# A change to a kernel

A Trainium2 kernel in raw Bass. Each change is traced through the code before it is run; then its result is given, and at the end why.

## The inputs

The reference program's inputs, by name, type and shape:

~~~text
L0_attn_a_hidden_states: float32 [2, 2048, 256]
L0_attn_a_Wq: float32 [256, 256]
L0_attn_a_Wk: float32 [256, 256]
L0_attn_a_Wv: float32 [256, 256]
L0_attn_a_Wc: float32 [256, 256]
L0_attn_a_terrace_mix: float32 [64]
L0_attn_a_index_decays: float32 [16, 64]
L0_attn_a_mega_decays: float32 [16]
L0_attn_b_w_gate: float32 [256, 4]
L0_attn_b_w_q: float32 [256, 128]
L0_attn_b_w_k: float32 [4, 256, 128]
L0_attn_b_w_v: float32 [4, 256, 256]
L0_attn_b_w_gk1: float32 [4, 256, 16]
L0_attn_b_w_gk2: float32 [4, 16, 128]
L0_attn_b_b_gk: float32 [4, 128]
L0_attn_b_w_ks: float32 [256, 128]
L0_attn_b_w_vs: float32 [256, 256]
L0_attn_b_w_gk1s: float32 [256, 16]
L0_attn_b_w_gk2s: float32 [16, 128]
L0_attn_b_b_gks: float32 [128]
L0_attn_b_w_g: float32 [256, 256]
L0_attn_b_w_o: float32 [256, 256]
L0_attn_b_norm_w: float32 [64]
L0_ffn_gate_w: float32 [16, 256]
L0_ffn_w_gate: float32 [16, 256, 128]
L0_ffn_w_up: float32 [16, 256, 128]
L0_ffn_w_down: float32 [16, 128, 256]
L0_ffn_ws_gate: float32 [256, 128]
L0_ffn_ws_up: float32 [256, 128]
L0_ffn_ws_down: float32 [128, 256]
~~~

## The kernel

This version passes the check below. Parts that the changes do not touch are left out, as marked.

~~~python
import numpy as np
import concourse.bass as bass
from concourse import mybir
from contextlib import ExitStack
F32 = mybir.dt.float32
BF16 = mybir.dt.bfloat16
U32 = mybir.dt.uint32
ALU = mybir.AluOpType
ACT = mybir.ActivationFunctionType
AX = mybir.AxisListType
ds = bass.ds
P = 128
# ... lines 13 to 17 left out
H, DH, SEG = 16, 16, 64
R = L // SEG
# ... lines 20 to 22 left out
CW = 512
# ... lines 24 to 28 left out
class Mem:
# ... lines 30 to 33 left out
    def sb(self, name, shape, dt=F32):
        return self.ctx.enter_context(self.nc.sbuf_tensor(self.tag + name, shape, dt))
    def ps(self, name, shape, dt=F32):
        return self.ctx.enter_context(self.nc.psum_tensor(self.tag + name, shape, dt))
# ... lines 38 to 48 left out
def make_identity(pool, ident, made):
    pool.memset(ident[:, :], 0.0).then_inc(made, 1)
    pool.wait_ge(made, 1)
    pool.affine_select(out=ident[:, :], in_=ident[:, :], compare_op=ALU.not_equal, fill=1.0, base=0,
                       pattern=[[-1, P]], channel_multiplier=1).then_inc(made, 1)
def phase_project(nc, x, wq, wk, wv, q_parts, k_parts, q_full, k_tok, v_tok, terrace_mix, index_decays, mega_decays,
                  tw, eid, decay, stream, sq, sk, kh, vh, vs,
                  ident, identb, mask):
    with ExitStack() as ctx:
# ... lines 58 to 63 left out
        TW = SEG + P
# ... lines 65 to 97 left out
        def _(sp):
# ... lines 99 to 108 left out
            for u in range(2):
                sp.dma_start(tmix[u * SEG:(u + 1) * SEG, :], terrace_mix).then_inc(cin, 16)
                sp.dma_start(dec[u * SEG:(u + 1) * SEG, :], index_decays).then_inc(cin, 16)
            sp.dma_start(lam_raw[:, :], mega_decays.to_broadcast([R, H])).then_inc(cin, 16)
            for n in range(NS):
# ... lines 114 to 123 left out
                if n == NSB + 2:
# ... lines 125 to 131 left out
                    sp.dma_start(vs[0:SEG, 0, EV:NT * EV], v_tok[0, SEG:P, 0:(NT - 1) * EV]).then_inc(head_in, 16)
                    sp.dma_start(vs[SEG:P, 0, :], v_tok[0, 0:SEG, :]).then_inc(head_in, 16)
# ... lines 134 to 162 left out
        def _(pool):
            pool.memset(eps[:, :], LN_EPS).then_inc(made, 1)
            pool.memset(ident[:, :], 0.0).then_inc(made, 1)
            pool.wait_ge(made, 2)
            pool.affine_select(out=ident[:, :], in_=ident[:, :], compare_op=ALU.not_equal, fill=1.0, base=0,
# ... lines 168 to 172 left out
            pool.affine_select(out=mask32[:, :], in_=mask32[:, :], compare_op=ALU.is_ge, fill=MASKED, base=SEG,
                               pattern=[[-1, TW]], channel_multiplier=1).then_inc(made, 1)
            pool.wait_ge(made, 5)
            pool.memset(mask32[SEG:P, 0:SEG], MASKED).then_inc(made, 1)
            pool.wait_ge(made, 6)
            pool.tensor_copy(identb[:, :], ident[:, :]).then_inc(made, 1)
# ... lines 179 to 183 left out
            pool.memset(mask[:, 1, 0:SEG], MASKED).then_inc(made, 1)
# ... lines 185 to 200 left out
        def _(dve):
# ... lines 202 to 251 left out
            nc.vector.tensor_scalar(lam[:, :], lam_raw[:, :], float(SEG), float(np.log(2.0)), ALU.mult,
# ... lines 253 to 255 left out
        def _(act):
# ... lines 257 to 316 left out
            for u in range(2):
                nc.scalar.activation(eid[u * SEG:(u + 1) * SEG, :, u], dec[u * SEG:(u + 1) * SEG, :],
# ... lines 319 to 323 left out
        def _(pe):
            pe.wait_ge(made, 3)
            def turn(n):
# ... lines 327 to 329 left out
                for k in range(KC):
                    for t in range(G):
                        ins = nc.tensor.transpose(p_T[k][:, t * P:(t + 1) * P], hn[:, t, k * P:(k + 1) * P], ident[:, :])
# ... lines 333 to 350 left out
            def turn_keys(n, i):
# ... lines 352 to 354 left out
                for t in range(2):
                    at = (2 * i + t) * P
                    for half in range(2):
                        ins = nc.tensor.transpose(p_k[i][:, t, half * P:(half + 1) * P],
                                                  full[:, n % 2, 2 + half, at:at + P], ident[:, :])
# ... lines 360 to 373 left out
NQ = 4
# ... lines 375 to 377 left out
def phase_attend(nc, q_parts, k_parts, k_tok, v_tok, tw, eid, decay, sq, sk, kh, vh, vs, ident, identb, mask, Y, kv_dram, x, q_full, wc, kvc,
                 q0, x0, wc_s, own, state, keep):
    with ExitStack() as ctx:
        m = Mem(nc, ctx, "at_")
        TW = SEG + P
# ... lines 383 to 388 left out
        STRIPS = [slice(x, x + R) for x in range(0, P, R)]
# ... lines 390 to 401 left out
        def unit(g, k):
            return g // NQ * UH + first[g % NQ] + k
        def unit_end(g):
            return unit(g, 0) + 1 + len(units[g % NQ])
# ... lines 406 to 408 left out
        Tt = m.sb("Tt", [P, NQ, NQ, TW])
# ... lines 410 to 413 left out
        half = m.sb("half", [P, NQ, P // 2])
# ... lines 415 to 423 left out
        M = m.ps("M", [P, CW])
# ... lines 425 to 428 left out
        s_S, s_mn, s_E = m.sem("S_written"), m.sem("minima"), m.sem("E_done")
# ... lines 430 to 433 left out
        s_TT, s_TTs, s_O, s_invt, s_Y = m.sem("TT"), m.sem("TTs"), m.sem("OT"), m.sem("inv_t"), m.sem("Y")
        s_P, s_pc, s_pT, s_pTs = m.sem("pcs_mm"), m.sem("pcs_copy"), m.sem("pcsT_mm"), m.sem("pcsT_copy")
        s_kvo, s_KV, s_kvr, s_K2 = m.sem("kvo"), m.sem("KV"), m.sem("kvr"), m.sem("K2")
        s_own, kvc_in, s_keep = m.sem("own"), m.sem("kvc_in"), m.sem("keep")
        s_den, s_kvn, ahead = m.sem("den"), m.sem("kvn"), m.sem("ahead")
# ... lines 439 to 441 left out
        def _(sp):
# ... lines 443 to 455 left out
            def load_kv(n):
# ... lines 457 to 459 left out
                sp.dma_start(vs[0:SEG, u, EV:NT * EV], v_tok[n, SEG:P, 0:(NT - 1) * EV]).then_inc(kv_in[u], 16)
                sp.dma_start(vs[SEG:P, u, :], v_tok[n, 0:SEG, :]).then_inc(kv_in[u], 16)
            load_qk(1)
            load_kv(1)
            for n in range(NHEAD):
# ... lines 465 to 470 left out
                sp.wait_ge(s_kvn, n + 1)
# ... lines 472 to 485 left out
        def _(pool):
# ... lines 487 to 490 left out
            pool.memset(vs[0:SEG, :, 0:EV], 0.0).then_inc(s_ready, 1)
# ... lines 492 to 519 left out
            def diag_sums(g):
                pool.wait_ge(s_E, unit(g, 0) + 1)
                w = P // 2
                pool.tensor_tensor(half[:, :, 0:w], Tt[:, g % NQ, :, SEG:SEG + w], Tt[:, g % NQ, :, SEG + w:TW], ALU.add
# ... lines 524 to 582 left out
        def _(act):
            act.wait_ge(s_ready, 1)
            def window_exps(g):
                q = g % NQ
                v = unit(g, 0)
# ... lines 588 to 590 left out
                for s in range(NQ):
                    at = s // 2 * CW + s % 2 * TW
                    ins = nc.scalar.activation(Tt[:, q, s, :], S[v % NS_B][:, at:at + TW], ACT.Exp,
                                               bias=mn[:, q, s, 0:1], scale=-1.0)
                ins.then_inc(s_E, 1)
            def exps(g, k):
                q = g % NQ
                v = unit(g, k)
                act.wait_ge(s_mn, v + 1)
                for i, (s, j, c0, w) in enumerate(units[q][k - 1]):
                    at = e_at[QUADS[q][s]] + c0
                    ins = nc.scalar.activation(E[:, at:at + w], S[v % NS_B][:, i * CW:i * CW + w], ACT.Exp,
                                               bias=mn[:, q, s, 1 + j:2 + j], scale=-1.0,
                                               accum_out=rs[:, q, s, 1 + j:2 + j])
                ins.then_inc(s_E, 1)
            def factors(g):
                act.wait_ge(s_diff, g + 1)
                nc.scalar.activation(f[:, g % NQ, :, :], diff[:, g % 2, :, :], ACT.Exp, scale=-1.0).then_inc(s_f, 1)
            def keep_pcs(n):
                act.wait_ge(s_P, (n + 1) * NQ)
                if n:
                    act.wait_ge(s_pT, n)
                nc.scalar.copy(pcs_s[:, :], pcs[:, :]).then_inc(s_pc, 1)
            def keep_pcsT(n):
                act.wait_ge(s_pT, n + 1)
                if n:
                    act.wait_ge(s_KV, n)
                nc.scalar.copy(pcsT[:, :], M[:, :]).then_inc(s_pTs, 1)
            def keep_kvr(n):
                act.wait_ge(s_KV, n + 1)
                if n:
                    act.wait_ge(s_K2, n)
                nc.scalar.copy(kvr[:, :], M[:, 0:KVW]).then_inc(s_kvr, 1)
            window_exps(0)
            for k in range(1, 1 + len(units[0])):
                exps(0, k)
            for g in range(NG):
                n, q = divmod(g, NQ)
                if g + 1 < NG:
                    window_exps(g + 1)
                    factors(g)
                    last = len(units[(g + 1) % NQ])
                    for k in range(1, 1 + last):
                        exps(g + 1, k)
                        if n and k == last and q == 0:
                            keep_pcs(n - 1)
                        if n and k == 4 and q == 1:
                            keep_pcsT(n - 1)
                        if n and k == last and q == 2:
                            keep_kvr(n - 1)
            factors(NG - 1)
            keep_pcs(NHEAD - 1)
            keep_pcsT(NHEAD - 1)
            keep_kvr(NHEAD - 1)
        @block.vector
        def _(dve):
            nc.vector.tensor_scalar(keep[:, :], tw[:, :], 1.0 / SCALE, -1.0 / SCALE, ALU.mult, ALU.add).then_inc(s_keep, 1)
            dve.wait_ge(s_ready, 1)
            def window_minima(g):
                v = unit(g, 0)
                dve.wait_ge(s_S, v + 1)
                nc.vector.tensor_reduce(
                    mn[:, g % NQ, :, 0].rearrange("p (b s) -> p b s", b=2),
                    S[v % NS_B][:, :].rearrange("p (b c) -> p b c", b=2)[:, :, 0:2 * TW].rearrange(
                        "p b (s c) -> p b s c", s=2), AX.X, ALU.min).then_inc(s_mn, 1)
            def minima(g, k):
                q = g % NQ
                v = unit(g, k)
                at = [s * KK + 1 + j for s, j, c0, w in units[q][k - 1]]
                w = units[q][k - 1][0][3]
                dve.wait_ge(s_S, v + 1)
                if len(at) == 1:
                    nc.vector.tensor_reduce(mn[:, q, :, :].rearrange("p s k -> p (s k)")[:, at[0]:at[0] + 1],
                                            S[v % NS_B][:, 0:w], AX.X, ALU.min).then_inc(s_mn, 1)
                else:
                    nc.vector.tensor_reduce(mn[:, q, :, :].rearrange("p s k -> p (s k)")[:, at[0]:at[1] + 1:at[1] - at[0]],
                                            S[v % NS_B][:, :].rearrange("p (i c) -> p i c", i=2)[:, :, 0:w], AX.X, ALU.min
                                            ).then_inc(s_mn, 1)
            def tops(g):
                q = g % NQ
                dve.wait_ge(s_mn, unit_end(g))
                nc.vector.tensor_reduce(top[:, g % 2, :], mn[:, q, :, :], AX.X, ALU.min).then_inc(s_top, 1)
            def inverses(g):
# ... lines 674 to 680 stand in the diff
            def outputs(g):
                n, q = divmod(g, NQ)
                b, h = divmod(n, H)
                o = M[:, 0:NQ * EV].rearrange("p (s e) -> p s e", s=NQ)
                dve.wait_ge(s_O, g + 1)
                nc.vector.reciprocal(inv_t[:, g % 2, :], o[:, :, DH]).then_inc(s_invt, 1)
                dve.wait_ge(s_invt, g + 1)
                for c in range(2):
                    ins = nc.vector.scalar_tensor_tensor(
                        Y[:, b * NT + c * 8 + q:b * NT + c * 8 + 8 - q:7 - 2 * q, h * DH:(h + 1) * DH], o[:, 2 * c:2 * c + 2, 0:DH], tw[:, 0:1],
                        inv_t[:, g % 2, 2 * c:2 * c + 2].unsqueeze(2).to_broadcast([P, 2, DH]), ALU.mult, ALU.mult)
                ins.then_inc(s_Y, 1)
            def normalise(n):
                u = n % 2
                dve.wait_ge(s_K2, n + 1)
                nc.vector.tensor_scalar(den[:, :], M[0:R, DH * DH:KVW], NOISE_EPS, None, ALU.add).then_inc(s_den, 1)
                dve.wait_ge(s_den, 2 * n + 1)
                nc.vector.reciprocal(rden[:, :], den[:, :]).then_inc(s_den, 1)
                dve.wait_ge(s_den, 2 * n + 2)
                if n >= 2:
                    dve.wait_ge(kv_out[u], n // 2 * 16)
                nc.vector.tensor_scalar(kvn[:, u, :], M[0:R, 0:DH * DH], rden[:, 0:1], None, ALU.mult).then_inc(s_kvn, 1)
            window_minima(0)
            for k in range(1, 1 + len(units[0])):
                minima(0, k)
            tops(0)
            for g in range(NG):
                n, q = divmod(g, NQ)
                if g + 1 == NG:
                    inverses(g)
                    keep_transposed(g)
                    outputs(g)
                    if n:
                        normalise(n - 1)
                    break
                window_minima(g + 1)
                for k in range(1, 1 + len(units[(g + 1) % NQ])):
                    minima(g + 1, k)
                    if k == 1:
                        keep_transposed(g)
                    if k == 3:
                        outputs(g)
                    if k == len(units[(g + 1) % NQ]):
                        inverses(g)
                    if n and k == 4 and q == 3:
                        normalise(n - 1)
                tops(g + 1)
            dve.wait_ge(s_keep, 1)
            normalise(NHEAD - 1)
        @block.tensor
        def _(pe):
            def window(g):
                n, q = divmod(g, NQ)
                u, v = n % 2, unit(g, 0)
                if q == 0 and n:
                    pe.wait_ge(qk_in[u], (n // 2 + u) * QK_LOADS)
                if v >= NS_B:
                    pe.wait_ge(s_E, v - NS_B + 1)
                for b in range(2):
                    for x in STRIPS:
                        nc.tensor.matmul(S[v % NS_B][x, b * CW:b * CW + 2 * TW], identb[:, x],
                                         mask[:, 1 if q == 0 and b == 0 else 0, :], start=True, stop=True)
                    for s in range(2 * b, 2 * b + 2):
                        t = QUADS[q][s]
                        lo = 0 if t else SEG
                        at = b * CW + s % 2 * TW
                        for x in STRIPS:
                            ins = nc.tensor.matmul(S[v % NS_B][x, at + lo:at + TW],
                                                   sq[:, u, t * P + x.start:t * P + x.stop],
                                                   sk[:, u, t * P - SEG + lo:(t + 1) * P], start=False, stop=True,
                                                   skip_group_check=True)
                ins.then_inc(s_S, 1)
            def scores(g, k):
                n, q = divmod(g, NQ)
                u, v = n % 2, unit(g, k)
                if v >= NS_B:
                    pe.wait_ge(s_E, v - NS_B + 1)
                for i, (s, j, c0, w) in enumerate(units[q][k - 1]):
                    t = QUADS[q][s]
                    for c in range(0, w, CW):
                        cw = min(CW, w - c)
                        at = i * CW + c
                        for x in STRIPS:
# ... lines 764 to 786 stand in the diff
                u = n % 2
                if q == 0 and n:
                    pe.wait_ge(kv_in[u], (n // 2 + u) * KV_LOADS)
                if g == 0:
                    pe.wait_ge(s_ready, 3)
                pe.wait_ge(s_TTs, g + 1)
                for s, t in enumerate(QUADS[q]):
                    for x in STRIPS:
                        v = vs if x.stop <= SEG else vh
                        ins = nc.tensor.matmul(M[x, s * EV:(s + 1) * EV], TTs[:, g % 2, s * P + x.start:s * P + x.stop],
                                               v[:, u, t * EV:(t + 1) * EV], start=True, stop=True)
                ins.then_inc(s_O, 1)
            touched = set()
            def add_to(j, cols, lhsT, rhs, n):
                ins = nc.tensor.matmul(pcs[j * R:(j + 1) * R, cols[0]:cols[1]].rearrange("p (b c) -> p b c", c=P),
                                       lhsT, rhs, start=(n, j) not in touched, stop=True, skip_group_check=True)
                touched.add((n, j))
                return ins
            def sums(g, s, parts):
                n, q = divmod(g, NQ)
                t = QUADS[q][s]
                if s == 0:
                    pe.wait_ge(s_c2, g + 1)
                    if q == 0 and n:
                        pe.wait_ge(s_pc, n)
                ins = None
                if 0 in parts:
                    ins = add_to(t % 4, (t // 4 * P, t // 4 * P + P), c2[:, g % 2, s, 0, PAD - 2 * t:PAD - 2 * t + R],
                                 Tt[:, q, s, SEG:TW].unsqueeze(1), n)
                for j, (c0, w) in enumerate(chunks(t)):
                    if j not in parts:
                        continue
                    for x in range(min(4, w // P)):
                        nb = (w // P - x + 3) // 4
                        at = e_at[t] + c0 + x * P
                        ins = add_to(x, (2 * j * P, (2 * j + nb) * P),
                                     c2[:, g % 2, s, 1 + j, PAD - 2 * t:PAD - 2 * t + R],
                                     E[:, at:at + nb * 4 * P].rearrange("p (b c) -> p b c", c=4 * P)[:, :, 0:P], n)
                if s == NQ - 1 and 1 in parts:
                    ins.then_inc(s_P, 1)
            def turn_pcs(n):
                pe.wait_ge(s_pc, n + 1)
                pe.wait_ge(s_Y, min(n * NQ + NQ + 2, NG))
                if n == NHEAD - 1:
                    pe.wait_ge(s_kvn, n)
                for j in range(4):
                    for x in STRIPS:
                        ins = nc.tensor.matmul(M[x, j * P:(j + 1) * P], pcs_s[:, j * P + x.start:j * P + x.stop], ident[:, :],
                                               start=True, stop=True)
                ins.then_inc(s_pT, 1)
            def products(n):
                pe.wait_ge(s_pTs, n + 1)
                pe.wait_ge(s_kvo, n + 1)
                pe.wait_ge(s_Y, min(n * NQ + NQ + 3, NG))
                for t in range(NT):
                    j = t % 4
                    ins = nc.tensor.matmul(M[j * R:(j + 1) * R, 0:KVW],
                                           pcsT[:, t // 4 * P + j * R:t // 4 * P + (j + 1) * R], kvo[:, t, :],
                                           start=(t < 4), stop=(t >= NT - 4))
                ins.then_inc(s_KV, 1)
            def decayed(n):
                pe.wait_ge(s_kvr, n + 1)
                pe.wait_ge(s_Y, min(n * NQ + NQ + 4, NG))
                nc.tensor.matmul(M[0:R, 0:KVW], decay[:, n % H, :], kvr[:, :], start=True, stop=True).then_inc(s_K2, 1)
            window(0)
            for k in range(1, 1 + len(units[0])):
                scores(0, k)
            def sums_of(g, s, parts):
                if g >= 0:
                    sums(g, s, parts)
            def next_scores(g, k):
                if g + 1 < NG and k <= len(units[(g + 1) % NQ]):
                    scores(g + 1, k)
            for g in range(NG):
                n, q = divmod(g, NQ)
# ... lines 862 to 869 stand in the diff
                next_scores(g, 3)
                values(g)
                sums_of(g - 1, 1, (0, 1))
                next_scores(g, 4)
                sums_of(g - 1, 2, (1,))
                sums_of(g - 1, 3, (0,))
                if n and q == 3:
                    decayed(n - 1)
                next_scores(g, 5)
                if n and q == 1:
                    turn_pcs(n - 1)
                if n and q == 2:
                    products(n - 1)
            sums(NG - 2, 3, (1,))
            for s in range(NQ):
                sums(NG - 1, s, (0, 1))
            turn_pcs(NHEAD - 1)
            products(NHEAD - 1)
            decayed(NHEAD - 1)
def phase_merge(nc, x, q_full, Y, kvc, q0, x0, wc_s, kv_dram, own, state, keep, hx, K):
    with ExitStack() as ctx:
        m = Mem(nc, ctx, "mg_")
        G = 2
        W = G * P
        NS = T // W
        SS = W // SEG
        LW = 2 * W
        ident = m.sb("ident", [P, P])
        kvc1 = m.sb("kvc1", [P, KC, R, DH])
        qs, x_s = m.sb("qT", [P, KC, T - LW]), m.sb("x", [P, (T - LW) // P, D])
        y = m.sb("y", [P, 2, G * D])
        yT = m.sb("yT", [P, 2, KC, W])
        lin = [m.ps(f"lin{u}", [P, G * D]) for u in range(2)]
        p_T = [m.ps(f"T{u}", [P, KC, W]) for u in range(2)]
        p_z = [m.ps(f"z{u}", [P, G * D]) for u in range(2)]
        NR = K * 4
        stats, mv = m.sb("stats", [P, NR, 6]), m.sb("mv", [P, NR, 2])
        varied, half, rstd, shift, nbias = (m.sb(k, [P, NR]) for k in ("varied", "half", "rstd", "shift", "nbias"))
        s_stat, s_var, s_rstd, s_hn = (m.sem(k) for k in ("stat", "var", "rstd", "hn"))
        made, kv_in = m.sem("made"), m.sem("kv_in")
        q_in, x_in = ([m.sem(f"{k}{c}") for c in range(NS // 2)] for k in ("q_in", "x_in"))
        s_state, s_lin, s_y, s_T, s_yT, s_zmm, s_z = (m.sem(k) for k in ("state", "lin", "y", "T", "yT", "zmm", "z"))
        block = ctx.enter_context(nc.Block())
        def queries(n, k, t, s):
            at = n * W + t * P + s * SEG
            return q0[:, k, at:at + SEG] if at < LW else qs[:, k, at - LW:at - LW + SEG]
        def residual(n):
            return x0[:, n * G:(n + 1) * G, :] if n < 2 else x_s[:, (n - 2) * G:(n - 1) * G, :]
        @block.sync
        def _(sp):
            for c in range(1, NS // 2):
                at = slice((c - 1) * LW, c * LW)
                sp.dma_start(qs[:, :, at], q_full[:, c * LW:(c + 1) * LW].rearrange("(k p) t -> p k t", k=KC)
                             ).then_inc(q_in[c], 16)
                sp.dma_start(x_s[:, (c - 1) * 2 * G:c * 2 * G, :], rows(x, c * LW, 2 * G)).then_inc(x_in[c], 16)
                if c == 1:
                    sp.dma_start(kvc1[:, :, :, :], kv_dram[H:2 * H, :, :, :].rearrange("(j h) d r e -> (h d) j r e", j=KC)
                                 ).then_inc(kv_in, 16)
        @block.gpsimd
        def _(pool):
            pool.memset(ident[:, :], 0.0).then_inc(made, 1)
            pool.wait_ge(made, 1)
            pool.affine_select(out=ident[:, :], in_=ident[:, :], compare_op=ALU.not_equal, fill=1.0, base=0,
                               pattern=[[-1, P]], channel_multiplier=1).then_inc(made, 1)
            pool.memset(half[:, :], -0.5).then_inc(made, 1)
            pool.wait_ge(made, 3)
            def scale_of(k):
                a, z = k * 4, (k + 1) * 4
                pool.wait_ge(s_var, z)
                pool.tensor_scalar(varied[:, a:z], mv[:, a:z, 1], LN_EPS, None, ALU.add).then_inc(s_rstd, 1)
                pool.wait_ge(s_rstd, 4 * k + 1)
                pool.tensor_tensor(rstd[:, a:z], varied[:, a:z], half[:, a:z], ALU.pow).then_inc(s_rstd, 1)
                pool.wait_ge(s_rstd, 4 * k + 2)
                pool.tensor_tensor(shift[:, a:z], mv[:, a:z, 0], rstd[:, a:z], ALU.mult).then_inc(s_rstd, 1)
                pool.wait_ge(s_rstd, 4 * k + 3)
                pool.tensor_scalar(nbias[:, a:z], shift[:, a:z], -1.0, None, ALU.mult).then_inc(s_rstd, 1)
            for n in range(2, NS):
                b, r0 = n * W // L, n * W % L // SEG
                if b and r0 == 0:
                    pool.wait_ge(kv_in, 16)
# ... lines 950 to 1005 left out
        def _(pe):
            def outputs(n):
# ... lines 1008 to 1012 left out
                for t in range(G):
                    for j in range(KC):
                        for s in range(2):
                            ins = nc.tensor.matmul(lin[n % 2][s * SEG:(s + 1) * SEG, t * D + j * P:t * D + (j + 1) * P],
# ... lines 1017 to 1020 left out
            def turn(n):
# ... lines 1022 to 1026 left out
                for k in range(KC):
                    for t in range(G):
                        ins = nc.tensor.transpose(p_T[n % 2][:, k, t * P:(t + 1) * P],
                                                  y[:, n % 2, t * D + k * P:t * D + (k + 1) * P], ident[:, :])
# ... lines 1031 to 1058 left out
def phase_moe(nc, acc, tw, gate, w_gu, w_down, xs, yb, memory_rows, x_out, tag, hx, K):
    with ExitStack() as ctx:
# ... lines 1061 to 1072 left out
        ident = m.sb("ident", [P, P])
# ... lines 1074 to 1086 left out
        varied, half = m.sb("varied", [P, NTT]), m.sb("half", [P, NTT])
# ... lines 1088 to 1100 left out
        tiles = m.sb("tiles", [P, 2, 2 * NE])
        before, step_at = m.sb("before", [P, NE]), m.sb("step_at", [P, NE])
# ... lines 1103 to 1116 left out
        bank = [m.ps(f"b{j}", [P, W]) for j in range(8)]
# ... lines 1118 to 1181 left out
        def _(pool):
            make_identity(pool, ident, made)
# ... lines 1184 to 1284 left out
        def _(dve):
# ... lines 1286 to 1380 left out
            nc.vector.tensor_scalar(spread[:, 0, :], ident[:, :], pe_j[:, 0:1], None, ALU.mult).then_inc(s_spread, 1)
# ... lines 1382 to 1385 left out
            nc.vector.tensor_scalar(spread[:, 1, :], ident[:, :], row_j[:, 0:1], None, ALU.mult).then_inc(s_spread, 1)
# ... lines 1387 to 1427 left out
        def _(pe):
            pe.wait_ge(made, 2)
            def turn(n):
# ... lines 1431 to 1434 left out
                for k in range(KC):
                    for t in range(G):
                        ins = nc.tensor.transpose(p_T[k][:, t * P:(t + 1) * P], hx[:, n * G + t, k * P:(k + 1) * P],
                                                  ident[:, :])
# ... lines 1439 to 1508 left out
            def turn_x(t):
# ... lines 1510 to 1512 left out
                for k in range(KC):
                    ins = nc.tensor.transpose(p_T[t % 2][:, k * P:(k + 1) * P], xg[:, t % NB, k * P:(k + 1) * P], ident[:, :])
# ... lines 1515 to 1523 left out
            def turn_h(t):
# ... lines 1525 to 1527 left out
                nc.tensor.transpose(bank[2 + t % 2][:, 0:P], hd[:, t % 2, :], ident[:, :]).then_inc(s_hT2, 1)
# ... lines 1529 to 1555 left out
def phase_route(nc, acc, tw_f, yb, w_gate, gx, hT_dram, tw_dram, weights, w_gk1t, w_gk2, w12):
    with ExitStack() as ctx:
# ... lines 1558 to 1564 left out
        ident = m.sb("ident", [P, P])
# ... lines 1566 to 1569 left out
        half = m.sb("half", [P, NTT])
# ... lines 1571 to 1639 left out
        def _(pool):
            make_identity(pool, ident, made)
# ... lines 1642 to 1805 left out
        def _(pe):
            pe.wait_ge(made, 14)
            def turn(n):
# ... lines 1809 to 1811 left out
                for k in range(KC):
                    for t in range(G):
                        ins = nc.tensor.transpose(p_T[k][:, t * P:(t + 1) * P], hx[:, first_tile(n) + t, k * P:(k + 1) * P],
                                                  ident[:, :])
# ... lines 1816 to 1861 left out
def phase_gla(nc, gx, hT_dram, wq, wk, wv, w12, bg, yb, o_dram, ident, later, won, wo, nw):
    with ExitStack() as ctx:
# ... lines 1864 to 1890 left out
        X, Y = m.sb("X", [P, 2, TOP + 1, UP]), m.sb("Y", [P, 2, TOP + 1, UP])
# ... lines 1892 to 1911 left out
        turned = [m.sem(f"turned{u}") for u in range(2)]
# ... lines 1913 to 1937 left out
        def _(sp):
# ... lines 1939 to 1946 left out
            def load_turned(a):
                if a >= 2:
                    sp.wait_ge(s_v, 2 * (a - 2) + 2)
                for k in range(KC):
                    for c in range(2):
                        sp.dma_start(hT[:, a % 2, k, 2 * c:2 * c + 2, :], hT_v[a // (B + 1), k, c]).then_inc(turned[a % 2], 16)
# ... lines 1953 to 1971 left out
        def _(pool):
            make_identity(pool, ident, made)
# ... lines 1974 to 2062 left out
        def _(act):
# ... lines 2064 to 2127 left out
            def keep_cross(i, p):
                q = 2 * i + p
                act.wait_ge(s_mask, 4 * q + 4)
                for x in range(P // BK):
                    k = slice(x * BK, x * BK + BH)
# ... lines 2133 to 2184 left out
        def _(dve):
# ... lines 2186 to 2267 left out
            def diagonals(i, p):
# ... lines 2269 to 2272 left out
                for x in range(P // BK):
                    k = slice(x * BK, (x + 1) * BK)
# ... lines 2275 to 2311 left out
        def _(pe):
# ... lines 2313 to 2317 left out
            def rows_T(a):
# ... lines 2319 to 2325 left out
                for j in range(2):
                    for k in range(KC):
                        for v in range(2):
                            ins = nc.tensor.transpose(GB[1 + j][:, (k * 2 + v) * P:(k * 2 + v + 1) * P],
                                                      hx[:, n % NH, 2 * j + v, k * P:(k + 1) * P], ident[:, :])
                    ins.then_inc(s_T, 1)
            def gate(a):
                if shared(a):
                    pe.wait_ge(turned[a % 2], (a // (B + 1) // 2 + 1) * 64)
# ... lines 2335 to 2367 left out
            def key_T(i):
# ... lines 2369 to 2372 left out
                for u in range(U):
                    ins = nc.tensor.transpose(O[:, u * P:(u + 1) * P], Y[:, i % 2, TOP, u * P:(u + 1) * P], ident[:, :])
                ins.then_inc(s_kT, 1)
            def product(i, l, u, h, out, keys, queries):
                r_h = slice(h * GK, (h + 1) * GK)
# ... lines 2378 to 2385 left out
            def scores_base(i, p):
# ... lines 2387 to 2392 left out
                for v in range(2):
                    for x in range(P // BK):
                        for h in range(GH):
                            k, u = slice(x * BK, (x + 1) * BK), 2 * p + v
                            product(i, BASE, u, h, base_at[k, h, v, :], x * BK, at(i, BASE, u, h, x * BK, (x + 1) * BK))
            def scores_half(i, p, s):
                l = LEVEL[s]
                carried(i, p, l - 1)
                for v in range(2):
                    for x in range(P // BK):
                        for h in range(GH):
                            k, u = slice(x * BK, (x + 1) * BK), 2 * p + v
# ... lines 2405 to 2441 left out
            def carry_out(i, p):
                pe.wait_ge(s_kE, i + 1)
                pe.wait_ge(s_y, 2 * i + p + 1)
                for v in range(2):
                    u = 2 * p + v
                    for h in range(GH):
                        r_h = slice(h * GK, (h + 1) * GK)
# ... lines 2449 to 2495 left out
def phase_final(nc, acc, hT_dram, o_dram, yb, ident, wg, won, tw, hT, hx):
    with ExitStack() as ctx:
# ... lines 2498 to 2502 left out
        half = m.sb("half", [P, G * GH])
# ... lines 2504 to 2652 left out
        def _(pe):
# ... lines 2654 to 2664 left out
            def turn(n):
# ... lines 2666 to 2668 left out
                for k in range(KC):
                    for t in range(G):
                        ins = nc.tensor.transpose(p_T[:, k, t * P:(t + 1) * P],
                                                  y[:, n % 2, t * D + k * P:t * D + (k + 1) * P], ident[:, :])
# ... lines 2673 to 2691 left out
def build(nc, a, ctx):
# ... lines 2693 to 2699 left out
    Y = whole(nc.sbuf_tensor("stream", [P, B * NT, D], F32))
    tw = whole(nc.sbuf_tensor("stream_tw", [P, NTT, TOPK], F32))
    with ExitStack() as shared:
# ... lines 2703 to 2710 left out
        ident = shared.enter_context(nc.sbuf_tensor("am_ident", [P, P], F32))
        identb = shared.enter_context(nc.sbuf_tensor("am_identb", [P, P], BF16))
        mask = shared.enter_context(nc.sbuf_tensor("am_mask", [P, 2, 2 * (SEG + P)], BF16))
        phase_project(nc, a["x"], a["a_wq"], a["a_wk"], a["a_wv"], q_parts, k_parts, q_full, k_tok, v_tok, a["a_mix"],
                      a["a_index_decays"], a["a_mega_decays"], gate_w, eid, decay, Y, sq, sk, kh, vh, vs, ident, identb, mask)
# ... lines 2716 to 2720 left out
        state = shared.enter_context(nc.sbuf_tensor("am_state", [P, 2, KC, 2 * P // SEG, HH, DH], F32))
        keep = shared.enter_context(nc.sbuf_tensor("am_keep", [P, 1], F32))
        phase_attend(nc, q_parts, k_parts, k_tok, v_tok, gate_w, eid, decay, sq, sk, kh, vh, vs, ident, identb, mask, Y,
# ... lines 2724 to 2730 left out
    with ExitStack() as shared:
        def tile(name, shape):
            return shared.enter_context(nc.sbuf_tensor("ready_" + name, shape, F32))
        ident, wg, won = tile("ident", [P, P]), tile("wg", [P, KC, D]), tile("won", [P, KC, D])
        wo, nw = tile("wo", [P, KC, D]), tile("nw", [P, 1])
        tw_b, hT = tile("tw_b", [P, NTT, TOPK]), tile("hT", [P, 2, KC, 4 * P])
        with ExitStack() as kept:
            def early(name, shape):
                return kept.enter_context(nc.sbuf_tensor("ready_" + name, shape, F32))
# ... lines 2740 to 2748 left out
            phase_gla(nc, gx, hT_dram, wq, wk, wv, w12, bg, yb, o_dram, ident, later, won, wo, nw)
        hx = tile("rows", [P, NTT, XW])
        phase_final(nc, Y, hT_dram, o_dram, yb, ident, wg, won, tw_b, hT, hx)
        phase_moe(nc, Y, tw, a["f_gate"], a["f_wgu"], a["f_wd"], xs, yb, None, a["out"], "m2_", hx, 1)
def kernel(**inputs):
# ... lines 2754 to 2762 left out
    arrays = {
# ... lines 2764 to 2768 left out
        "a_mix": a["terrace_mix"].reshape(SEG, 1),
# ... lines 2770 to 2797 left out
~~~

## The check

Each version is built for the chip and then run in the instruction-level simulator with its race detector on. The run must end, and the outputs must be finite and agree with the reference within bounds. A version can fail by a data race, a semaphore race, a deadlock, NaN or inf, wrong values, a read of memory that it has not written, or a refusal by the build. The simulator fills memory that was never written with NaN and refuses most reads of bytes that still belong to an earlier tile.

## Change 1, to the kernel above

~~~diff
--- before.py
+++ after.py
@@ -674,7 +674,7 @@
                 dve.wait_ge(s_tot, g + 1)
                 nc.vector.reciprocal(inv[:, g % 2, :], tot[:, g % 2, :]).then_inc(s_inv, 1)
             def keep_transposed(g):
-                dve.wait_ge(s_TT, g + 1)
+                dve.wait_ge(s_TT, 2 * g + 2)
                 if g >= 2:
                     dve.wait_ge(s_O, g - 1)
                 nc.vector.tensor_copy(TTs[:, g % 2, :], M[:, :]).then_inc(s_TTs, 1)
@@ -764,23 +764,24 @@
                             ins = nc.tensor.matmul(S[v % NS_B][x, at:at + cw], sq[:, u, t * P + x.start:t * P + x.stop],
                                                    sk[:, u, c0 + c:c0 + c + cw], start=True, stop=True)
                 ins.then_inc(s_S, 1)
-            def turned(g):
+            def turned(g, e):
                 q = g % NQ
-                pe.wait_ge(s_E, unit(g, 0) + 1)
-                if g:
-                    pe.wait_ge(s_Y, g)
-                if g >= NQ and q == 2:
-                    pe.wait_ge(s_pTs, g // NQ)
-                if g >= NQ and q == 3:
-                    pe.wait_ge(s_kvr, g // NQ)
-                if g >= 2 * NQ and q == 0:
-                    pe.wait_ge(s_kvn, g // NQ - 1)
+                if e:
+                    pe.wait_ge(s_TT, 2 * g + 1)
+                else:
+                    pe.wait_ge(s_E, unit(g, 0) + 1)
+                    if g:
+                        pe.wait_ge(s_Y, g)
+                    if g >= NQ and q == 2:
+                        pe.wait_ge(s_pTs, g // NQ)
+                    if g >= NQ and q == 3:
+                        pe.wait_ge(s_kvr, g // NQ)
+                    if g >= 2 * NQ and q == 0:
+                        pe.wait_ge(s_kvn, g // NQ - 1)
+                half = slice(e * SEG, (e + 1) * SEG)
                 for s in range(NQ):
-                    for e in range(2):
-                        for x in STRIPS:
-                            ins = nc.tensor.matmul(M[x, s * P + e * SEG:s * P + (e + 1) * SEG],
-                                                   Tt[:, q, s, e * SEG + x.start:e * SEG + x.stop],
-                                                   ident[:, e * SEG:(e + 1) * SEG], start=True, stop=True)
+                    ins = nc.tensor.transpose(M[:, s * P + e * SEG:s * P + (e + 1) * SEG],
+                                              Tt[half, q, s, e * SEG:e * SEG + P], ident[half, half])
                 ins.then_inc(s_TT, 1)
             def values(g):
                 n, q = divmod(g, NQ)
@@ -862,8 +863,9 @@
                 if g + 1 < NG:
                     window(g + 1)
                 sums_of(g - 2, 3, (1,))
+                turned(g, 0)
                 next_scores(g, 1)
-                turned(g)
+                turned(g, 1)
                 next_scores(g, 2)
                 sums_of(g - 1, 0, (0, 1))
                 sums_of(g - 1, 2, (0,))
~~~

### Trace

1. The hunks, in order.
 - Hunk 1: `keep_transposed` on VectorE now waits `s_TT` for `2 * g + 2` instead of `g + 1`. It reads PSUM tile `M` and writes `TTs`.
 - Hunk 2: `turned(g)` becomes `turned(g, e)`. Call e=0 keeps the old waits on `s_E`, `s_Y`, `s_pTs`, `s_kvr` and `s_kvn`. Call e=1 waits only `s_TT >= 2 * g + 1`. The 32-column matmuls become `transpose` on 64 partitions, and a local name `half` appears. Each call increments `s_TT` once.
 - Hunk 3: `turned(g, 0)` stands before `next_scores(g, 1)`, and `turned(g, 1)` stands where `turned(g)` stood.

2. Semaphore arithmetic. Group 0: e=0 brings `s_TT` to 1, e=1 waits 1 and brings it to 2, and VectorE waits 2. Group 5: values 11 and 12, waits 11 and 12. Last group NG-1: 2·NG-1 and 2·NG. All increments are on TensorE, whose matmuls complete in program order, so value 2g+1 can only mean the e=0 half of g and 2g+2 both halves. The counts close.

3. Does another wait on `s_TT` survive with the old count? The printed waits are only in `keep_transposed` and `turned`. Lines 588 to 590 of `window_exps`, and much of the Pool block, are left out. `Tt` has NQ slots, so `window_exps(g)` must follow the readers of group g-4, which include `sums` as well as `turned`. `s_P` rises once per group, on `sums(g, 3, (1,))`, which TensorE issues two iterations after `turned(g, 1)`, so a wait on it would cover both. Whether those lines use it is not printed. No printed line shows a stale count.

4. Values. The old matmul gave `M[i, s*P + e*SEG + j]` = `Tt[e*SEG + j, q, s, e*SEG + i]`, since column j of `ident[:, e*SEG:...]` selects partition e*64+j. The new input `Tt[half, q, s, e*SEG:e*SEG + P]` is [64, 128]. For e=1 it holds partitions 64..127 and columns 64..191, and TW = 192, so it is in bounds. `in.T @ identity` with `ident[half, half]`, a 64x64 identity block, gives [128, 64] with the same element at (i, j). For s=0..3 and e=0,1 the columns start at 0, 64, ..., 448, so all 512 columns and 128 partitions are written. `keep_transposed` reads `M[:, :]`, all of it fresh. The values agree.

5. Legality. Input and identity start at the same partition, 0 or 64, and the Trainium skill's TensorE page allows tile starts at 0/32/64/96. The contraction is 64 rows, the stationary width 128 and the moving width 64. The output starts at partition 0 with 64 fp32 columns inside one 2 KiB bank. `Tt` and `M` take the default F32, and `am_ident` is F32, so the transpose writes fp32 from fp32. `transpose` with a fp32 `ident` stands elsewhere, though on full 128x128 blocks; the smaller block satisfies the same formula `out = in.T @ identity`. The operands close.

6. PSUM row tiles. e=0 uses array rows 0..63 and e=1 rows 64..127, and both write the same quadrants of bank `M`. The skill's PSUM page says two writes from different row tiles of one tiling mode to one bank and quadrant collide. Are they ordered? `pe.wait_ge(s_TT, 2 * g + 1)` is met by the increment attached to the last e=0 transpose, on its completion; the three before it completed in order. Between the calls TensorE issues only `scores(g + 1, 1)`, into `S`. Next, `values(g)` writes `M` after `s_TTs >= g + 1`, hence after the VectorE copy, hence after 2g+2. No overlap remains.
 - `first_mm` style clearing: each transpose may clear the bank's bits, but nothing accumulates across these outputs, and data stays. Nothing is lost.

7. Earlier users of `M` before e=0, now one `scores` earlier.
 - `values(g-1)` was read by `outputs(g-1)`; `pe.wait_ge(s_Y, g)` covers it.
 - `turn_pcs` at q=1 was read by `keep_pcsT`; at q=2 `s_pTs >= n`.
 - `products` at q=2 was read by `keep_kvr`; at q=3 `s_kvr >= n`.
 - `decayed` at q=3 was read by `normalise`; at q=0 from g=8, `s_kvn >= g // NQ - 1`, that is 1 at g=8, after `normalise(0)`. At g=4 no `decayed` has run, so the missing wait harmlessly skips.
 All these waits sit in the e=0 branch, and e=1 inherits them by the `s_TT` wait. The hazards close.

8. Can the earlier position deadlock? At iteration g TensorE now blocks before `scores(g+1, 1)`, so each awaited event must not need those scores.
 - `s_Y >= g`: VectorE iteration g-1 calls `outputs(g-1)` after `minima(g, 3)`. Scores (g,1..5) were issued in TensorE iteration g-1, and `values(g-1)` too.
 - `s_E >= unit(g,0)+1`: `window_exps(g)` runs in ScalarE iteration g-1 and needs `window(g)`, issued in iteration g-1.
 - `s_pTs` at g=6 (n=1): `keep_pcsT(0)` follows `exps(6, 4)` in ScalarE iteration 5, needing `scores(6, 4)` and `turn_pcs(0)`, both issued in TensorE iteration 5.
 - `s_kvr` at g=7: `keep_kvr(0)` follows `exps(7, last)`, needing `scores(7, last)` and `products(0)`, issued in iteration 6.
 - `s_kvn` at g=8: `normalise(0)` runs in VectorE iteration 7 after `minima(8, 4)`, with `decayed(0)` issued in TensorE iteration 7.
 Before g=5, `keep_pcs(0)` needs `s_P >= 4`, from `sums(3, 3, (1,))` at the start of TensorE iteration 5. That stands ahead of `turned(5, 0)`, so ScalarE is not starved. None depends on scores of g+1.

9. VectorE then needs `minima(g+1, 1)` before `keep_transposed(g)`. TensorE issues `scores(g+1, 1)` and then `turned(g, 1)`, so the order matches. `turned(g, 1)` waits only on an earlier instruction of its own queue. In the last group `next_scores` does nothing, both halves issue back to back under the same wait, and VectorE goes through `inverses`, `keep_transposed` and `outputs`. No cycle appears.

10. The name `half`. The assignment makes `half` local to `turned`; `diag_sums` still uses the SBUF tile of `phase_attend`. There is no other printed call of `turned` with the old signature; `turned[a % 2]` in `phase_gla` is a separate list in another function. That closes by scope.

11. Reads of `Tt` by e=0 are earlier than before, yet behind `s_E >= unit(g, 0) + 1`, which the last `ins.then_inc(s_E, 1)` of `window_exps(g)` raises after four in-order activations. `ident` is written before this phase.

12. Weighing. The riskiest new access is the e=1 write from rows 64..127 into bank `M` just written from rows 0..63. `pe.wait_ge(s_TT, 2 * g + 1)` closes it. The residue is an unseen consumer of `s_TT` in left-out lines, and the smaller transpose shape at the builder. The printed lines point to a pass.

Verdict before the run: it passes the check (chance of passing: 86 in 100).

### Result

The version passed the check. It also gave the right result on a Trainium2 chip.

## Why change 1 passed

A near version failed with a data race:

~~~text
PsumBankConflict: PSUM bank conflict (core 0): PE WRITE(at_M) and the earlier PE WRITE(at_M) both use PSUM bank 7, partitions 0-31, and nothing orders them: the earlier instruction is PE instruction #348 and engine PE is only synchronized with PE instructions through #304. PSUM collision: two Tensor Engine matmuls from different row tiles (stationary operands at SBUF partitions 0 and 64, tiling mode 64x128) write the same PSUM bank quadrant (partitions 0-127 and 0-127) without ordering. The PE array runs different row tiles of one tiling mode concurrently; on trn2 this is NRT error 1004 (PSUM_COLLISION) at 4 or more fp32 columns per matmul and silently wrong sums at 1-2 columns.
[cut]
~~~

From that version to this one:

~~~diff
--- before.py
+++ after.py
@@ -675,5 +675,5 @@
                 nc.vector.reciprocal(inv[:, g % 2, :], tot[:, g % 2, :]).then_inc(s_inv, 1)
             def keep_transposed(g):
-                dve.wait_ge(s_TT, g + 1)
+                dve.wait_ge(s_TT, 2 * g + 2)
                 if g >= 2:
                     dve.wait_ge(s_O, g - 1)
@@ -765,20 +765,22 @@
                                                    sk[:, u, c0 + c:c0 + c + cw], start=True, stop=True)
                 ins.then_inc(s_S, 1)
-            def turned(g):
+            def turned(g, e):
                 q = g % NQ
-                pe.wait_ge(s_E, unit(g, 0) + 1)
-                if g:
-                    pe.wait_ge(s_Y, g)
-                if g >= NQ and q == 2:
-                    pe.wait_ge(s_pTs, g // NQ)
-                if g >= NQ and q == 3:
-                    pe.wait_ge(s_kvr, g // NQ)
-                if g >= 2 * NQ and q == 0:
-                    pe.wait_ge(s_kvn, g // NQ - 1)
-                for e in range(2):
-                    half = slice(e * SEG, (e + 1) * SEG)
-                    for s in range(NQ):
-                        ins = nc.tensor.transpose(M[:, s * P + e * SEG:s * P + (e + 1) * SEG],
-                                                  Tt[half, q, s, e * SEG:e * SEG + P], ident[half, half])
+                if e:
+                    pe.wait_ge(s_TT, 2 * g + 1)
+                else:
+                    pe.wait_ge(s_E, unit(g, 0) + 1)
+                    if g:
+                        pe.wait_ge(s_Y, g)
+                    if g >= NQ and q == 2:
+                        pe.wait_ge(s_pTs, g // NQ)
+                    if g >= NQ and q == 3:
+                        pe.wait_ge(s_kvr, g // NQ)
+                    if g >= 2 * NQ and q == 0:
+                        pe.wait_ge(s_kvn, g // NQ - 1)
+                half = slice(e * SEG, (e + 1) * SEG)
+                for s in range(NQ):
+                    ins = nc.tensor.transpose(M[:, s * P + e * SEG:s * P + (e + 1) * SEG],
+                                              Tt[half, q, s, e * SEG:e * SEG + P], ident[half, half])
                 ins.then_inc(s_TT, 1)
             def values(g):
@@ -862,6 +864,7 @@
                     window(g + 1)
                 sums_of(g - 2, 3, (1,))
+                turned(g, 0)
                 next_scores(g, 1)
-                turned(g)
+                turned(g, 1)
                 next_scores(g, 2)
                 sums_of(g - 1, 0, (0, 1))
~~~

The place most likely to break is PSUM tile `M`. The e=0 transposes read stationary operands from SBUF partitions 0 to 63, and the e=1 transposes from 64 to 127, so they are two row tiles, and both write all 128 partitions of one bank. The rule comes from the PSUM skill page and the message: different row tiles of one tiling mode must not write one bank quadrant unordered. Queue order is not enough, because the array runs row tiles concurrently.

`pe.wait_ge(s_TT, 2 * g + 1)` keeps it right. The increment that meets it is attached to the last e=0 transpose, and the tensor-engine page says matmuls complete in program order, so all four are done.

The near version issued the same eight transposes under `for e in range(2):` with no wait between halves and one increment per group. Its message names that pair: PE writes of `at_M`, operands at partitions 0 and 64, mode 64x128, with PE instruction #348 unordered and PE synchronized only through #304.

The kernel before the change was protected otherwise: each of its matmuls contracted over all 128 partitions of `Tt` and `ident`, so there was only one row tile. `dve.wait_ge(s_TT, 2 * g + 2)` then keeps the copy behind both halves. The call order puts `scores(g + 1, 1)` between the halves. That the order saves time is likely, and not run.

The trace in hindsight. The forecast was right. Step 6 decided it: it found the row-tile pair in bank `M` and closed it with the completion wait, and the near version's message names the same pair. Recounted: `s_TT` reaches 11 and 12 for group 5, the output columns start at 0, 64, up to 448, and `normalise(0)` does precede the `s_kvn` wait at g=8. Step 3 rested on left-out lines for the reuse of `Tt` slots, and step 12 left open whether the builder takes the 64-row transpose. The build and simulator run settle that it takes it and that no race was found over `Tt` there; the chip run gave the right result.

To carry over. When a full-height TensorE operation is split into pieces of one tiling mode whose stationary operands start at different SBUF partitions and whose outputs share a PSUM bank quadrant, check for a wait on the earlier piece's completion or an explicit drain, not merely queue order. Then recount every wait on the semaphore that now rises once per piece.
